# Relative-position attention: a second, row-contiguous copy of the projected keys for the content matmuls of the logits

A Trainium2 kernel in raw Bass, reviewed for correctness before it was run.

## The reference

~~~python
import numpy as np
import jax
import jax.numpy as jnp
def _softmax(x, axis=-1):
    return jax.nn.softmax(x, axis=axis)
def _gelu(x):
    return jax.nn.gelu(x, approximate=True)
def _silu(x):
    return jax.nn.silu(x)
def _sigmoid(x):
    return jax.nn.sigmoid(x)
def _layernorm(x, axis=-1, eps=1e-05):
    m = jnp.mean(x, axis=axis, keepdims=True)
    v = jnp.var(x, axis=axis, keepdims=True)
    return (x - m) / jnp.sqrt(v + eps)
def _scatter_add(tgt, idx, src, axis=0):
    return tgt.at[idx].add(src)
def _segment_sum(src, seg, n):
    return jax.ops.segment_sum(src, seg, n)
kernel_name = 'mk_perceiver_d1_seqx_r2_40a6de'
def setup_inputs(seed: int=0):
    np.random.seed(seed)
    _w = jnp.asarray
    def _rec_inputs():
        import jax
        import jax.numpy as jnp
        _rk = jax.random.key(seed)
        x = -0.0002928 + 1 * jax.random.normal(jax.random.fold_in(_rk, 1), (4, 128, 512), jnp.float32)
        _lenS = 128 - jax.random.randint(jax.random.fold_in(_rk, 7), (4,), 0, max(1, 128 // 4) + 1, jnp.int32)
        _lenS2 = 2048 - jax.random.randint(jax.random.fold_in(_rk, 8), (4,), 0, max(1, 2048 // 4) + 1, jnp.int32)
        _ctx_1024P = jax.random.normal(jax.random.fold_in(_rk, 11), (4, 16, 512), jnp.float32)
        _ctx_1024c = jax.random.dirichlet(jax.random.fold_in(_rk, 511), 0.3 * jnp.ones((16,), jnp.float32), (4, 2048))
        _ctx_1024t = jnp.einsum('bsk,bkd->bsd', _ctx_1024c, _ctx_1024P)
        _ctx_1024t = _ctx_1024t * jax.lax.rsqrt(jnp.mean(jnp.square(_ctx_1024t)) + 1e-12) * 0.953939
        ctx_1024 = -1.39393e-06 + 0.999914 * (_ctx_1024t + 0.3 * jax.random.normal(jax.random.fold_in(_rk, 611), (4, 2048, 512), jnp.float32))
        return (x, ctx_1024)
    x, ctx_1024 = _rec_inputs()
    def _L0_xattn_setup():
        import jax, jax.numpy as jnp
        import numpy as np
        B, S, D, H = (2, 1024, 512, 16)
        DK = D // H
        key = jax.random.key(seed)
        ks = jax.random.split(key, 11)
        s = 1.0 / np.sqrt(D)
        w = lambda k: jax.random.normal(k, (D, D), jnp.float32) * s
        b = lambda k: jax.random.normal(k, (D,), jnp.float32) * s
        return {'query': jax.random.normal(ks[0], (B, S, D), jnp.float32), 'key': jax.random.normal(ks[1], (B, S, D), jnp.float32), 'value': jax.random.normal(ks[2], (B, S, D), jnp.float32), 'Wq': w(ks[3]), 'bq': b(ks[4]), 'Wk': w(ks[5]), 'bk': b(ks[6]), 'Wv': w(ks[7]), 'bv': b(ks[8]), 'Wo': w(ks[9]), 'bo': b(ks[10])}
    _L0_xattn_all = _L0_xattn_setup()
    _L0_xattn_in = {k: v for k, v in _L0_xattn_all.items() if k in ('Wq', 'bq', 'Wk', 'bk', 'Wv', 'bv', 'Wo', 'bo')}
    del _L0_xattn_all
    def _L0_attn_setup():
        import jax, jax.numpy as jnp
        import numpy as np
        N_HEADS = 16
        MAX_DIST = 64
        key = jax.random.key(seed)
        ks = jax.random.split(key, 7)
        B, S, D = (16, 256, 512)
        hd = D // N_HEADS
        num_rel = 2 * MAX_DIST + 1
        s = 0.02
        return {'x': jax.random.normal(ks[0], (B, S, D), dtype=jnp.float32), 'Wq': jax.random.normal(ks[1], (D, D), dtype=jnp.float32) * s, 'Wk': jax.random.normal(ks[2], (D, D), dtype=jnp.float32) * s, 'Wv': jax.random.normal(ks[3], (D, D), dtype=jnp.float32) * s, 'Eq': jax.random.normal(ks[4], (num_rel, hd), dtype=jnp.float32) * s, 'Ek': jax.random.normal(ks[5], (num_rel, hd), dtype=jnp.float32) * s, 'Ev': jax.random.normal(ks[6], (num_rel, hd), dtype=jnp.float32) * s}
    _L0_attn_all = _L0_attn_setup()
    _L0_attn_in = {k: v for k, v in _L0_attn_all.items() if k in ('Wq', 'Wk', 'Wv', 'Eq', 'Ek', 'Ev')}
    del _L0_attn_all
    def _L0_ffn_setup():
        import jax, jax.numpy as jnp
        import numpy as np
        import math
        DIM = 512
        NUM_HEADS = 16
        SHARED_HEADS = 1
        ROUTED_HEADS = 3
        HEAD_DIM = DIM // NUM_HEADS
        B, N = (2, 1024)
        key = jax.random.key(seed)
        ks = jax.random.split(key, 16)
        s = 1.0 / math.sqrt(DIM)
        inp = {'x': jax.random.normal(ks[0], (B, N, DIM), dtype=jnp.float32), 'Wq': jax.random.uniform(ks[1], (DIM, DIM), minval=-s, maxval=s), 'bq': jax.random.uniform(ks[2], (DIM,), minval=-s, maxval=s), 'Wk': jax.random.uniform(ks[3], (DIM, DIM), minval=-s, maxval=s), 'bk': jax.random.uniform(ks[4], (DIM,), minval=-s, maxval=s), 'Wv': jax.random.uniform(ks[5], (DIM, DIM), minval=-s, maxval=s), 'bv': jax.random.uniform(ks[6], (DIM,), minval=-s, maxval=s), 'Wp': jax.random.uniform(ks[7], (DIM, DIM), minval=-s, maxval=s), 'bp': jax.random.uniform(ks[8], (DIM,), minval=-s, maxval=s), 'Wr': jax.random.uniform(ks[9], (NUM_HEADS - SHARED_HEADS, DIM), minval=-s, maxval=s), 'br': jax.random.uniform(ks[10], (NUM_HEADS - SHARED_HEADS,), minval=-s, maxval=s), 'Ws': jax.random.uniform(ks[11], (2, DIM), minval=-s, maxval=s), 'bs': jax.random.uniform(ks[12], (2,), minval=-s, maxval=s), 'temperature': jnp.full((NUM_HEADS, 1, 1), float(np.log(np.expm1(1.0 / 0.24))), dtype=jnp.float32), 'query_embedding': 0.02 * jax.random.normal(ks[13], (NUM_HEADS, 1, HEAD_DIM), dtype=jnp.float32)}
        return inp
    _L0_ffn_all = _L0_ffn_setup()
    _L0_ffn_in = {k: v for k, v in _L0_ffn_all.items() if k in ('Wq', 'bq', 'Wk', 'bk', 'Wv', 'bv', 'Wp', 'bp', 'Wr', 'br', 'Ws', 'bs', 'temperature', 'query_embedding')}
    del _L0_ffn_all
    return {'x': x, 'ctx_1024': ctx_1024, 'L0_xattn_Wq': _L0_xattn_in['Wq'], 'L0_xattn_bq': _L0_xattn_in['bq'], 'L0_xattn_Wk': _L0_xattn_in['Wk'], 'L0_xattn_bk': _L0_xattn_in['bk'], 'L0_xattn_Wv': _L0_xattn_in['Wv'], 'L0_xattn_bv': _L0_xattn_in['bv'], 'L0_xattn_Wo': _L0_xattn_in['Wo'], 'L0_xattn_bo': _L0_xattn_in['bo'], 'L0_attn_Wq': _L0_attn_in['Wq'], 'L0_attn_Wk': _L0_attn_in['Wk'], 'L0_attn_Wv': _L0_attn_in['Wv'], 'L0_attn_Eq': _L0_attn_in['Eq'], 'L0_attn_Ek': _L0_attn_in['Ek'], 'L0_attn_Ev': _L0_attn_in['Ev'], 'L0_ffn_Wq': _L0_ffn_in['Wq'], 'L0_ffn_bq': _L0_ffn_in['bq'], 'L0_ffn_Wk': _L0_ffn_in['Wk'], 'L0_ffn_bk': _L0_ffn_in['bk'], 'L0_ffn_Wv': _L0_ffn_in['Wv'], 'L0_ffn_bv': _L0_ffn_in['bv'], 'L0_ffn_Wp': _L0_ffn_in['Wp'], 'L0_ffn_bp': _L0_ffn_in['bp'], 'L0_ffn_Wr': _L0_ffn_in['Wr'], 'L0_ffn_br': _L0_ffn_in['br'], 'L0_ffn_Ws': _L0_ffn_in['Ws'], 'L0_ffn_bs': _L0_ffn_in['bs'], 'L0_ffn_temperature': _L0_ffn_in['temperature'], 'L0_ffn_query_embedding': _L0_ffn_in['query_embedding']}
def reference(x, ctx_1024, L0_xattn_Wq, L0_xattn_bq, L0_xattn_Wk, L0_xattn_bk, L0_xattn_Wv, L0_xattn_bv, L0_xattn_Wo, L0_xattn_bo, L0_attn_Wq, L0_attn_Wk, L0_attn_Wv, L0_attn_Eq, L0_attn_Ek, L0_attn_Ev, L0_ffn_Wq, L0_ffn_bq, L0_ffn_Wk, L0_ffn_bk, L0_ffn_Wv, L0_ffn_bv, L0_ffn_Wp, L0_ffn_bp, L0_ffn_Wr, L0_ffn_br, L0_ffn_Ws, L0_ffn_bs, L0_ffn_temperature, L0_ffn_query_embedding):
    import jax
    import jax.numpy as jnp
    def _L0_xattn_ref(query, key, value, Wq, bq, Wk, bk, Wv, bv, Wo, bo):
        import jax, jax.numpy as jnp
        import numpy as np
        B, S, D, H = (2, 1024, 512, 16)
        DK = D // H
        Bq, Sq, _ = query.shape
        Sk = key.shape[1]
        q = (query @ Wq + bq).reshape(Bq, Sq, H, DK)
        k = (key @ Wk + bk).reshape(Bq, Sk, H, DK)
        v = (value @ Wv + bv).reshape(Bq, Sk, H, DK)
        scores = jnp.einsum('bqhd,bkhd->hbqk', q, k) / np.sqrt(DK)
        attn = jax.nn.softmax(scores.reshape(H * Bq, Sq, Sk), axis=0).reshape(H, Bq, Sq, Sk)
        out = jnp.einsum('hbqk,bkhd->bqhd', attn, v).reshape(Bq, Sq, H * DK)
        return out @ Wo + bo
    def _L0_attn_ref(x, Wq, Wk, Wv, Eq, Ek, Ev):
        import jax, jax.numpy as jnp
        import numpy as np
        N_HEADS = 16
        MAX_DIST = 64
        B, S, D = x.shape
        H = N_HEADS
        hd = D // H
        r = jnp.arange(S)
        rel = jnp.clip(r[:, None] - r[None, :], -MAX_DIST, MAX_DIST) + MAX_DIST
        def proj(W):
            return jnp.einsum('bsd,de->bse', x, W).reshape(B, S, H, hd).transpose(0, 2, 1, 3)
        q, k, v = (proj(Wq), proj(Wk), proj(Wv))
        a_q = Eq[rel]
        a_k = Ek[rel]
        a_v = Ev[rel]
        content = jnp.einsum('bhld,bhmd->bhlm', q, k)
        rel_k = jnp.einsum('bhld,lmd->bhlm', q, a_k)
        rel_q = jnp.einsum('bhmd,lmd->bhlm', k, a_q)
        pos_pos = jnp.einsum('lmd,lmd->lm', a_q, a_k)
        scale = 1.0 / hd ** 0.5
        logits = (content + rel_k + rel_q + pos_pos) * scale
        attn = jax.nn.softmax(logits, axis=-1)
        out = jnp.einsum('bhlm,bhmd->bhld', attn, v) + jnp.einsum('bhlm,lmd->bhld', attn, a_v)
        return out.transpose(0, 2, 1, 3).reshape(B, S, D)
    def _L0_ffn_ref(x, Wq, bq, Wk, bk, Wv, bv, Wp, bp, Wr, br, Ws, bs, temperature, query_embedding):
        import jax, jax.numpy as jnp
        import numpy as np
        import math
        DIM = 512
        NUM_HEADS = 16
        SHARED_HEADS = 1
        ROUTED_HEADS = 3
        HEAD_DIM = DIM // NUM_HEADS
        B, N = (2, 1024)
        Bsz, Nn, C = x.shape
        H, hd = (NUM_HEADS, HEAD_DIM)
        def heads(W, b):
            y = x @ W.T + b
            return y.reshape(Bsz, Nn, H, hd).transpose(0, 2, 1, 3)
        q = heads(Wq, bq)
        k = heads(Wk, bk)
        v = heads(Wv, bv)
        q_norm = q / jnp.linalg.norm(q, axis=-1, keepdims=True)
        q_scaled = (q_norm + query_embedding[None]) * jax.nn.softplus(temperature)[None]
        attn = jnp.einsum('bhqd,bhkd->bhqk', q_scaled, k) / math.sqrt(hd)
        attn = jax.nn.softmax(attn, axis=-1)
        h = jnp.einsum('bhqk,bhkd->bhqd', attn, v)
        h = h.transpose(0, 2, 1, 3).reshape(Bsz, Nn, C)
        gates = jax.nn.softmax(h @ Wr.T + br, axis=-1)
        _, idx = jax.lax.top_k(gates, ROUTED_HEADS)
        mask = jax.nn.one_hot(idx, H - SHARED_HEADS, dtype=gates.dtype).sum(axis=-2)
        routed_gates = gates * mask * ROUTED_HEADS
        sw = jax.nn.softmax(h @ Ws.T + bs, axis=-1)
        shared_gates = sw * SHARED_HEADS
        weight_0 = sw * 2.0
        shared_gates = weight_0[..., 0:1] * shared_gates
        routed_gates = weight_0[..., 1:2] * routed_gates
        masked_gates = jnp.concatenate([shared_gates, routed_gates], axis=-1)
        out = h * masked_gates.sum(axis=-1, keepdims=True)
        return out @ Wp.T + bp
    x = x + _L0_xattn_ref(_layernorm(x, axis=-1), ctx_1024, ctx_1024, L0_xattn_Wq, L0_xattn_bq, L0_xattn_Wk, L0_xattn_bk, L0_xattn_Wv, L0_xattn_bv, L0_xattn_Wo, L0_xattn_bo)
    x = x + _L0_attn_ref(_layernorm(x, axis=-1), L0_attn_Wq, L0_attn_Wk, L0_attn_Wv, L0_attn_Eq, L0_attn_Ek, L0_attn_Ev)
    x = x + _L0_ffn_ref(_layernorm(x, axis=-1), L0_ffn_Wq, L0_ffn_bq, L0_ffn_Wk, L0_ffn_bk, L0_ffn_Wv, L0_ffn_bv, L0_ffn_Wp, L0_ffn_bp, L0_ffn_Wr, L0_ffn_br, L0_ffn_Ws, L0_ffn_bs, L0_ffn_temperature, L0_ffn_query_embedding)
    return x
_drawn_inputs = setup_inputs
def setup_inputs(seed=0):
    import zlib
    import numpy as np
    out = dict(_drawn_inputs(seed))
    spreads = {'L0_ffn_temperature': (4.151041507720947, 0.6)}
    factors = {'L0_xattn_bo': 24.718,
     'L0_attn_Wq': 8.0,
     'L0_attn_Wk': 8.0,
     'L0_attn_Wv': 2.979,
     'L0_attn_Eq': 64.0,
     'L0_attn_Ek': 64.0,
     'L0_attn_Ev': 64.0,
     'L0_ffn_Wq': 138.682,
     'L0_ffn_bq': 200.0,
     'L0_ffn_Wk': 26.143,
     'L0_ffn_bk': 200.0,
     'L0_ffn_bv': 28.361,
     'L0_ffn_bp': 45.671,
     'L0_ffn_Wr': 200.0,
     'L0_ffn_br': 200.0,
     'L0_ffn_Ws': 8.0,
     'L0_ffn_bs': 200.0,
     'L0_ffn_query_embedding': 89.801}
    for name, (base, spread) in spreads.items():
        noise = np.random.default_rng([zlib.crc32(name.encode()), seed]).standard_normal(out[name].shape)
        drawn = base * np.exp(spread * noise) if base else spread * noise
        out[name] = jnp.asarray(drawn.astype(out[name].dtype))
    for name, factor in factors.items():
        out[name] = (out[name] * factor).astype(out[name].dtype)
    return out
~~~

## The kernel before

This version passed the check below.

Parts that the change does not touch are left out, as marked.

~~~python
from contextlib import ExitStack
import concourse.bass as bass
import numpy as np
from concourse import mybir
F32 = mybir.dt.float32
F32R = mybir.dt.float32r
ACT = mybir.ActivationFunctionType
ALU = mybir.AluOpType
AX = mybir.AxisListType
P = 128
B = 4
D = 512
C = D // P
H = 16
HD = D // H
J = P // HD
G = B * C
SK = 2048
T = SK // P
NR = 15
NG = NR + 2
EPS = 1e-5
LB = 32
LG = P // LB
WIN = P + LB - 1
ROWS = J * WIN
RUN = ROWS - LB + 1
PITCH = ROWS + LB + 4
GROUP = P * PITCH - LB
NROUND = 4 * C
SLOTS = 6
SCALE = float(HD) ** -0.5
def program(nc, a, out):
    with ExitStack() as ctx:
        def sb(name, shape, dt=F32):
            return ctx.enter_context(nc.sbuf_tensor(name, shape, dt))
        def sem(name):
            return ctx.enter_context(nc.semaphore(name))
        x_res = sb("x_res", [P, B, D])
        with ExitStack() as first:
            q_t = first.enter_context(nc.sbuf_tensor("q_t", [P, C, D], F32))
            late = first.enter_context(nc.sbuf_tensor("late", [P, 2, D], F32))
            acc = first.enter_context(nc.sbuf_tensor("acc", [P, 2, D], F32))
            odd_hi = first.enter_context(nc.sbuf_tensor("odd_hi", [P, C, D], F32R))
            odd_lo = first.enter_context(nc.sbuf_tensor("odd_lo", [P, C, D], F32R))
# ... lines 46 to 53 left out
        v_buf = sb("v_buf", [P, 2, B, D])
        extra = sb("extra", [P, 4096])
        bv_all = extra[:, 2048:2560]
        bo_all = extra[:, 2560:3072]
        ev_rel = extra[:, :].rearrange("p (l d) -> p l d", d=HD)
        bias3 = extra[:, 0:3 * D].rearrange("p (n e) -> p n e", n=3)
        ident = sb("ident", [P, P])
        m_all = sb("m_all", [P, P])
# ... lines 62 to 64 left out
        q_add = sb("q_add", [P, C])
        stats = sb("stats", [P, B, 6])
        mean_var = sb("mean_var", [P, B, 2])
        rstd = sb("rstd", [P, B])
        temp = sb("temp", [P, H + C])
        soft = sb("soft", [P, 3, H + C])
        rmax = sb("rmax", [P, B * H])
        rsum = sb("rsum", [P, B * H])
        rinv = sb("rinv", [P, B * H])
        w_gate = sb("w_gate", [P, C, NG])
        b_gate = sb("b_gate", [P, NG])
        gate = sb("gate", [P, B, NG])
        gtmp = sb("gtmp", [P, B, 8])
        eps = gtmp[:, 0, 7:8]
        top8 = sb("top8", [P, B, 8])
        ps = ctx.enter_context(nc.psum_tensor("ps", [P, 8, 512], F32))
        def half(n, lo, hi):
            return s_buf[:, n, lo:hi, :].rearrange("p (c a) q -> p c (a q)", a=4)
        pieces = s_buf[:, :, :, :].rearrange("p n (e a) q -> p n e (a q)", e=8)
        ctx_parts = ((x_hi, x_lo), (odd_hi, odd_lo))
        def v_of(t):
            return v_buf[:, t % 2]
        projections = []
        for n in range(C * T + 3):
            if n < C * T:
                projections.append(("K",) + divmod(n, C))
            if n >= 3:
                projections.append(("V",) + divmod(n - 3, B))
        def k_step(t, i):
            return projections.index(("K", t, i))
        def v_step(t, b):
            return projections.index(("V", t, b))
        POOL_PIECES = 6
        LAST_ORDER = (2, 3, 0, 1)
        def piece(t, p, n=1):
            return pieces[:, t % 2, p:p + n, :]
        y_ln0, y_ln = v_buf[:, 1], v_buf[:, 0]
        def ln_bank(k, b):
            return 4 + b if k == 1 else b
        x_t0, wq_raw, wk_raw, wv_raw = (half(0, 16 * n, 16 * n + 16) for n in range(4))
        pos_w = tab[:, 2, :]
        k_lb = v_buf[:, 0].rearrange("p b n -> p (b n)").rearrange("p (h l b) -> p h l b", h=C, b=B)
        q_lb = k_t[:, :, :].rearrange("p h (l b) -> p h l b", b=B)
        def by_row(t):
            return t.rearrange("p l b -> p b l")
        scratch = nc.dram_tensor("rel_scratch", (2, C, LG * GROUP), F32, kind="Internal").ap()
        ring = blocks[:, :].rearrange("p g j q -> p (g j q)")
        flat = s_buf[:, :, :, :].rearrange("p n h q -> p (n h q)")
        def staged(n):
            base = n % SLOTS * 2 * ROWS
            return ring[:, base:base + 2 * ROWS].rearrange("p (g j w) -> p g j w", g=2, j=J)
        def rows_of(t):
            return t.rearrange("p (b r) -> p b r", b=B)
        def rk_part(u):
            return rows_of(flat[:, u * B * ROWS:(u + 1) * B * ROWS])
        def rq_part(u):
            slot = u % 3
            if slot == 2:
                return rows_of(extra[:, 0:B * ROWS])
            return rows_of(flat[:, (C + slot) * B * ROWS:(C + slot + 1) * B * ROWS])
        def heads(t):
            return t.rearrange("p b (j w) -> p b j w", j=J)[:, :, :, 0:P]
        lg_all = flat[:, 0:G * ROWS].rearrange("p (u b j w) -> p u b j w", u=C, b=B, j=J)[:, :, :, :, 0:P]
        def lg(u):
            return flat[:, u * B * ROWS:(u + 1) * B * ROWS].rearrange("p (n w) -> p n w", w=WIN)[:, :, 0:P]
        ev_rows = v_buf[:, 1]
        def per_head(t, b):
            return t[:, :].rearrange("p (c b j o) -> p b c j o", c=C, b=B, o=1)[:, b].broadcast_to([P, C, J, HD])
        def by_head(t):
            return t.rearrange("p (c j d) -> p c j d", c=C, j=J)
        q3 = s_buf[:, 1, 0:16, :].rearrange("p (b a) n -> p b (a n)", b=B)
        sq3 = s_buf[:, 1, 16:32, :].rearrange("p (b a) n -> p b (a n)", b=B)
        q3_t = s_buf[:, 1, 32:48, :].rearrange("p (c a) n -> p c (a n)", c=C)
        r3 = ps[:, 3, 0:B * H]
        SUMS = 2
        def lg3(u):
            return s_buf[:, 0, u * H:(u + 1) * H, :]
        def probs_t(u):
            return blocks[:, u * B:(u + 1) * B]
        names = """x_in wq_in wk_in wv_in cols_in bv_in bo_in tab_in ctx_in ctx_hi ctx_lo wkv_hi wkv_lo wraw_in wsplit_hi wsplit_lo
            tab_mul ones_done pos_psum pos_done x_hi_done x_lo_done small_in
            ident_done stats_done mv_done eps_done std_done rstd_done ln_done tr_done q_psum qadd_done qblk_done xb_done
            kv_psum kv_evac v_ready s_psum s_evac max_done m_steps m_psum m_sbuf sub_dve sub_pool exp_done
            sum_done z_steps r_sbuf r_psum attn_dve attn_pool av_done late_evac acc_done acc_psum
            wo_psum x1_done
            ev_in kf_evac q2_psum q2_evac k2_psum v2_psum v2_evac rel_psum rq_evac rk_evac
            rel_out_0 rel_out_1 rel_out_2 rel_out_3 rel_out_4 rel_out_5
            rq_in_0 rq_in_1 rq_in_2 rq_in_3 rk_in_0 rk_in_1 rk_in_2 rk_in_3
            lg_psum lg_done max2 sub2 exp2 sum2 rinv2
            at_psum at_done at_dve av2 av2_evac av2_t av2_mul av2_done ev2 ev_t ev_mul x2_done
            soft_a soft_b soft_c soft_d
            b3_in xp_done
            q3_psum q3_bias q3_sq q3_ss q3_rt q3_rn q3_rsp qe_done q3_done q3t_psum q3t_act q3t_dve k3_psum k3_evac v3_psum v3_done
            lg3_psum max3 sub3 exp3 sum3 rinv3 rexp3 rb_psum ot3_done at3_psum at3_done av3 ot3_evac ot3_hi ot3_lo
            g_psum g_bias g_max g_sub g_exp g_top g_steps y_psum fin_done out_done""".split()
        s = {n: sem(n) for n in names}
        block = ctx.enter_context(nc.Block())
        WEIGHTS = [("Wo1", "kv_psum", k_step(T - 1, C - 1) + 1), ("Wk2", "kv_psum", 8 * T), ("Wq2", "wo_psum", B), ("Wv2", "k2_psum", C),
                   ("Wq3", "q2_psum", C), ("Wk3", "v2_psum", B), ("Wv3", "q3_psum", B), ("Wp3", "k3_psum", C)]
        @block.sync
        def _(sp):
            def load(dst, src, name):
                sp.dma_start(dst, src).then_inc(s[name], 16)
            x_rows = a["x"].rearrange("b q e -> q b e")
            load(x_res[:], x_rows, "x_in")
            load(wq_raw, a["Wq1"], "wq_in")
            load(cols[:], a["cols"], "cols_in")
            load(wk_raw, a["Wk1"], "wk_in")
            load(raw[:], a["ctxT"][0], "ctx_in")
            load(tab[:, :, 0:2 * P - 1], a["RelTab"], "tab_in")
            load(wv_raw, a["Wv1"], "wv_in")
            load(bv_all, a["bv1"].partition_broadcast(P), "bv_in")
            load(bo_all, a["bo1"].partition_broadcast(P), "bo_in")
            def ctx_load(t):
                sp.wait_ge(s["ctx_hi"], C * t)
                sp.wait_ge(s["ctx_lo"], C * t)
                load(raw[:], a["ctxT"][t], "ctx_in")
            ctx_load(1)
            load(temp[:, 0:H], a["temp"].partition_broadcast(P), "small_in")
            load(temp[:, H:H + C], a["temp_rows"], "small_in")
            load(w_gate[:], a["Wg"], "small_in")
            load(b_gate[:], a["bg"].partition_broadcast(P), "small_in")
            for t in range(2, T):
                ctx_load(t)
            def weight_load(n):
                if n == 0:
                    sp.wait_ge(s["ctx_hi"], C * T)
                    sp.wait_ge(s["ctx_lo"], C * T)
                else:
                    sp.wait_ge(s["wsplit_lo"], n)
                load(raw[:], a[WEIGHTS[n][0]], "wraw_in")
            def rel_store(n):
                kind = n // 2 % 2
                sp.wait_ge(s["rk_evac" if kind else "rq_evac"], n // 4 * 2 + n % 2 + 1)
                first = (n // 4 + kind * C) * LG * GROUP + 2 * (n % 2) * GROUP
                dst = bass.AP(scratch.tensor, first, [[PITCH, P], [GROUP, 2], [1, ROWS]])
                load(dst, staged(n).rearrange("p g j w -> p g (j w)"), f"rel_out_{n % SLOTS}")
            def rel_load(kind, u):
                for n in (4 * u + 2 * kind, 4 * u + 2 * kind + 1):
                    sp.wait_ge(s[f"rel_out_{n % SLOTS}"], 16 * (n // SLOTS + 1))
                first = (u + kind * C) * LG * GROUP + LB - 1
                rows = bass.AP(scratch.tensor, first, [[B * PITCH - 1, P], [PITCH, B], [1, RUN]])
                dst = rk_part(u) if kind else rq_part(u)
                load(dst[:, :, 0:RUN], rows, f"rk_in_{u}" if kind else f"rq_in_{u}")
            for n in range(4):
                weight_load(n)
# ... lines 211 to 224 left out
            sp.wait_ge(s["lg_psum"], 3)
            load(ev_rel, a["EvRel"], "ev_in")
            weight_load(5)
            sp.wait_ge(s["ev2"], 4)
# ... lines 229 to 236 left out
        def _(pe):
            mm = nc.tensor.matmul
            PARTS = ((0, 0), (0, 1), (1, 0))
            x_parts, w_parts = (x_hi, x_lo), (w_hi, w_lo)
# ... lines 241 to 245 left out
            def proj_t(slot, bank, done, hg, low_ready=None, x_parts=x_parts):
                for n, (u, v) in enumerate(PARTS):
                    if n == 2 and low_ready is not None:
                        pe.wait_ge(s[low_ready[0]], low_ready[1])
                    for c in range(C):
                        last = mm(ps[:, bank, :], w_parts[v][:, slot, c, hg * P:(hg + 1) * P], x_parts[u][:, c, :],
                                  start=n + c == 0, stop=n == 2 and c == C - 1)
                last.then_inc(done, 1)
            def proj_half(slot, bank, done, hg, k):
                terms = [(u, v, c) for u, v in PARTS for c in range(C)]
                for u, v, c in terms[6 * k:6 * k + 6]:
                    last = mm(ps[:, bank, :], w_parts[v][:, slot, c, hg * P:(hg + 1) * P], x_parts[u][:, c, :],
                              start=(u, v, c) == terms[0], stop=(u, v, c) == terms[-1], skip_group_check=True)
                if k == 1:
                    last.then_inc(done, 1)
            def proj_n(slot, bank, done, b, x_parts=x_parts):
                for n, (u, v) in enumerate(PARTS):
                    for c in range(C):
                        last = mm(ps[:, bank, :], x_parts[u][:, c, b * P:(b + 1) * P], w_parts[v][:, slot, c, :],
                                  start=n + c == 0, stop=n == 2 and c == C - 1)
                last.then_inc(done, 1)
            def out_proj1(b):
                for n, c in enumerate(LAST_ORDER):
                    pe.wait_ge(s["x_lo_done"], n + 1)
                    for u, v in PARTS:
                        last = mm(ps[:, b, :], ctx_parts[1][u][:, c, b * P:(b + 1) * P], w_parts[v][:, 0, c, :],
                                  start=n + u + v == 0, stop=n == C - 1 and u == 1)
                last.then_inc(s["wo_psum"], 1)
            def out_proj(slot, bank, done, b, x_parts=x_parts, low_ready=None):
                for n, (u, v) in enumerate(PARTS):
                    if n == 2 and low_ready is not None:
                        pe.wait_ge(s[low_ready], b + 1)
                    for c in range(C):
                        last = mm(ps[:, bank, :], x_parts[u][:, b, c * P:(c + 1) * P], w_parts[v][:, slot, c, :],
                                  start=n + c == 0, stop=n == 2 and c == C - 1)
                last.then_inc(done, 1)
# ... lines 282 to 296 left out
            def score(t, w):
# ... lines 298 to 305 left out
                for b in range(B):
                    for j in range(J):
                        rows, keys = slice(j * HD, (j + 1) * HD), slice(b * P, (b + 1) * P)
                        pair = ps[:, j, :].rearrange("p (i q v) -> p i q v", i=2, v=2)[:, b // 2, :, b % 2]
                        last = mm(pair, k_t[rows, w, keys], q_t[rows, w, keys], start=True, stop=True, skip_group_check=True)
                last.then_inc(s["s_psum"], 1)
            def attend(t, w):
# ... lines 313 to 335 left out
                for b in range(B):
                    for j in range(J):
                        h = w * J + j
                        last = mm(ps[j * HD:(j + 1) * HD, bank, b * P:(b + 1) * P], v_of(t)[:, b, h * HD:(h + 1) * HD],
                                  probs[:, j, b // 2, :, b % 2], start=b == 0 and (t == 0 or w >= 2),
                                  stop=t == T - 1 or w >= 2, skip_group_check=True)
                last.then_inc(s["av_done"], 1)
            pe.wait_ge(s["ident_done"], 2)
            for b in range(B):
                transposes(y_ln0, 0, b)
            pe.wait_ge(s["wq_in"], 16)
            pe.wait_ge(s["x_hi_done"], C)
            for hg in range(C):
                for c in range(C):
                    last = mm(ps[:, hg, :], wq_raw[:, c, hg * P:(hg + 1) * P], x_t0[:, c, :],
                              start=c == 0, stop=c == C - 1)
                last.then_inc(s["q_psum"], 1)
            pe.wait_ge(s["tab_mul"], 1)
            pe.wait_ge(s["ones_done"], 1)
            mm(ps[:, 5, 0:2 * P - 1], r_all[0:HD, :], pos_w[0:HD, 0:2 * P - 1], start=True,
               stop=True).then_inc(s["pos_psum"], 1)
            for t in range(T):
                for w in range(C):
                    project_k(t, w)
                    if t >= 2:
                        attend(t - 2, w)
                    if C * t + w >= 3:
                        project_v(*divmod(C * t + w - 3, B))
                    score(t, w)
            for w in range(C):
                if w < 3:
                    project_v(T - 1, w + 1)
                attend(T - 2, w)
            for w in LAST_ORDER:
                attend(T - 1, w)
            weight_ready(0)
            for b in range(B):
                out_proj1(b)
                if b >= 2:
                    transposes(y_ln, 1, b - 2)
            for b in range(2, B):
                transposes(y_ln, 1, b)
            weight_ready(1)
            pe.wait_ge(s["x_hi_done"], 3 * C)
            def keys2(hg, k):
                if hg == 0 and k == 1:
                    pe.wait_ge(s["x_lo_done"], 2 * C)
                if k == 0 and hg > 0:
                    pe.wait_ge(s["kf_evac"], hg)
                proj_half(1, 4, s["k2_psum"], hg, k)
            def queries2(hg, k):
                if k == 0 and hg > 0:
                    pe.wait_ge(s["q2_evac"], hg)
                if k == 0 and hg == 0:
                    weight_ready(2)
                proj_half(0, 5, s["q2_psum"], hg, k)
            def relative(n):
                hg, kind, part = n // 4, n // 2 % 2, n % 2
                rows_lb, table = (q_lb, 0) if kind else (k_lb, 1)
                if n == 0:
                    pe.wait_ge(s["x1_done"], B)
                elif n % 4 in (1, 2):
                    pe.wait_ge(s["rq_evac"], 2 * hg + n % 4)
                else:
                    pe.wait_ge(s["rk_evac"], 2 * ((n - 1) // 4) + (1 if n % 4 == 3 else 2))
                if part == 0:
                    pe.wait_ge(s["q2_evac" if kind else "kf_evac"], hg + 1)
                for g in (2 * part, 2 * part + 1):
                    for j in range(J):
                        rows = slice(j * HD, (j + 1) * HD)
                        group = rows_lb[rows, hg, g * LB:(g + 1) * LB, :].rearrange("p l b -> p (l b)")
                        window = P - LB * (g + 1)
                        last = mm(ps[:, j, g % 2 * WIN:(g % 2 + 1) * WIN], group, tab[rows, table, window:window + WIN],
                                  start=True, stop=True, skip_group_check=True)
                last.then_inc(s["rel_psum"], 1)
            def values2(b, bank):
                if b == 0:
                    weight_ready(3)
                if b < 2:
                    pe.wait_ge(s["rk_evac"], 2 * C)
                else:
                    pe.wait_ge(s["at_done"], B + b - 1)
                proj_n(1, bank, s["v2_psum"], b)
            def logits(u):
                pe.wait_ge(s[f"rq_in_{u}"], 16)
                if u == 0:
                    pe.wait_ge(s["kf_evac"], C)
                    pe.wait_ge(s["q2_evac"], C)
                else:
                    pe.wait_ge(s["lg_done"], u)
                for j in range(J):
                    for b in range(B):
                        mm(ps[:, 4 + j, b * P:(b + 1) * P], heads(rq_part(u))[:, b, j, :], ident[:],
                           start=b == 0, stop=False, is_transpose=True, skip_group_check=True)
                for b in range(B):
                    for j in range(J):
                        rows = slice(j * HD, (j + 1) * HD)
                        last = mm(ps[:, 4 + j, b * P:(b + 1) * P], q_lb[rows, u, :, b], k_lb[rows, u, :, b],
                                  start=False, stop=True, skip_group_check=True)
                last.then_inc(s["lg_psum"], 1)
            def attention_t(u):
                base = 0 if u < 2 else 4
                if u < C - 1:
                    pe.wait_ge(s["exp2"], u + 1)
                if u == 0:
                    pe.wait_ge(s["v2_evac"], 2)
                elif u == 2:
                    pe.wait_ge(s["lg_done"], C)
                for b in range(B):
                    if u == 1:
                        pe.wait_ge(s["at_done"], b + 1)
                    if u == C - 1:
                        pe.wait_ge(s["at_dve"], b + 1)
                        pe.wait_ge(s["exp2"], C + b)
                    for j in range(J):
                        last = nc.tensor.transpose(ps[:, base + b, j * P:(j + 1) * P], lg_all[:, u, b, j, :], ident[:])
                    last.then_inc(s["at_psum"], 1)
            for k in range(2):
                keys2(0, k)
            for k in range(2):
                queries2(0, k)
                relative(k)
            for hg in range(1, C):
                for k in range(2):
                    keys2(hg, k)
                    relative(4 * hg - 2 + k)
                for k in range(2):
                    queries2(hg, k)
                    relative(4 * hg + k)
            logits(0)
            for n in range(14, 16):
                relative(n)
            logits(1)
            values2(0, 0)
            logits(2)
            values2(1, 1)
            attention_t(0)
            logits(3)
            attention_t(1)
            attention_t(2)
            values2(2, 0)
            values2(3, 1)
            attention_t(3)
            pe.wait_ge(s["v2_evac"], B)
            for hg in range(C):
                if hg < 2:
# ... lines 482 to 484 left out
                for b in range(B):
                    if hg == C - 1:
                        pe.wait_ge(s["at_done"], 2 * B + b + 1)
                    for j in range(J):
                        part = slice((hg * J + j) * HD, (hg * J + j + 1) * HD)
                        last = mm(ps[j * HD:(j + 1) * HD, b, hg * P:(hg + 1) * P], v_buf[:, 1, b, part],
                                  probs_t(hg)[:, b, j, :], start=hg == 0, stop=hg == C - 1, skip_group_check=True)
                    if hg == C - 1:
                        last.then_inc(s["av2"], 1)
            def attended_t(b):
# ... lines 495 to 497 left out
                last.then_inc(s["av2_t"], 1)
            pe.wait_ge(s["ev_in"], 16)
            for bank in range(4):
                if bank == 1:
                    for b in range(B):
                        attended_t(b)
                for n in range(8):
                    for i in range(4):
                        l = i * HD + bank * 8 + n
                        last = mm(ps[i * HD:(i + 1) * HD, 4 + bank, n * 64:(n + 1) * 64], ev_rel[:, l, :],
                                  blocks[:, :, :, l].rearrange("p (u b) j -> p b u j", u=C), start=n == 0, stop=n == 7,
                                  skip_group_check=True)
# ... lines 510 to 538 left out
            def logits3(u):
# ... lines 540 to 545 left out
                for b in range(B):
                    for j in range(J):
                        rows = slice(j * HD, (j + 1) * HD)
                        cols_b = slice(b * P, (b + 1) * P)
                        last = mm(ps[:, j, cols_b], q3_t[rows, u, cols_b], k_t[rows, u, cols_b], start=True, stop=True,
                                  skip_group_check=True)
                last.then_inc(s["lg3_psum"], 1)
# ... lines 553 to 562 left out
            def values3_sum(u):
# ... lines 564 to 567 left out
                for b in range(B):
                    for j in range(J):
                        h = u * J + j
                        last = mm(ps[j * HD:(j + 1) * HD, b, u * P:(u + 1) * P], v_buf[:, 1, b, h * HD:(h + 1) * HD],
                                  probs_t(u)[:, b, j, :], start=u == 0, stop=u == C - 1, skip_group_check=True)
                    if u == C - 1:
                        last.then_inc(s["av3"], 1)
            def gates(b):
                pe.wait_ge(s["ot3_done"], b + 1)
                for hg in range(C):
                    last = mm(ps[:, 4 + b, 0:NG], k_t[:, b, hg * P:(hg + 1) * P], w_gate[:, hg, :],
                              start=hg == 0, stop=hg == C - 1)
                last.then_inc(s["g_psum"], 1)
# ... lines 581 to 622 left out
        def _(act):
# ... lines 624 to 631 left out
            def ctx_split(t, b):
                if b == 0:
                    act.wait_ge(s["ctx_in"], 16 * t + 16)
                if t >= 2:
                    act.wait_ge(s["kv_psum"], v_step(t - 2, b) + 1)
                rows = slice(b * P, (b + 1) * P)
                copy(ctx_parts[t % 2][0][:, :, rows], raw[:, :, rows]).then_inc(s["ctx_hi"], 1)
            def k_copy(t, i):
                act.wait_ge(s["kv_psum"], k_step(t, i) + 1)
# ... lines 641 to 688 left out
            EXPS_EARLY = ((), (1, 2, 3), (5, 6), ())
            EXPS_LATE = ((0,), (4,), (7,), ())
# ... lines 691 to 748 left out
            def keys2(hg):
                act.wait_ge(s["k2_psum"], hg + 1)
                copy(by_row(k_lb[:, hg]), ps[:, 4, :].rearrange("p (b l) -> p b l", b=B)).then_inc(s["kf_evac"], 1)
            def queries2(hg):
                act.wait_ge(s["q2_psum"], hg + 1)
                copy(by_row(q_lb[:, hg]), ps[:, 5, :].rearrange("p (b l) -> p b l", b=B)).then_inc(s["q2_evac"], 1)
            def relative(n):
                act.wait_ge(s["rel_psum"], n + 1)
                if n >= SLOTS:
                    act.wait_ge(s[f"rel_out_{n % SLOTS}"], 16 * (n // SLOTS))
                copy(staged(n), ps[:, 0:J, 0:2 * WIN].rearrange("p j (g w) -> p g j w", g=2)).then_inc(s["rk_evac"], 1)
            def values2(b, bank):
                act.wait_ge(s["v2_psum"], b + 1)
                copy(v_buf[:, 1, b, :], ps[:, bank, :]).then_inc(s["v2_evac"], 1)
            def exp2(u):
                act.wait_ge(s["sub2"], u + 1)
                if u < C - 1:
                    nc.scalar.activation(lg(u), lg(u), ACT.Exp, scale=SCALE).then_inc(s["exp2"], 1)
                    return
                for b in range(B):
                    for n in range(b * J, b * J + J):
# ... lines 770 to 823 left out
            def exp3(u):
                act.wait_ge(s["sub3"], u + 1)
                if u >= SUMS:
                    nc.scalar.activation(lg3(u), lg3(u), ACT.Exp, scale=SCALE).then_inc(s["exp3"], 1)
                    return
                for n in range(H):
                    last = nc.scalar.activation(lg3(u)[:, n, :], lg3(u)[:, n, :], ACT.Exp, scale=SCALE,
# ... lines 831 to 866 left out
        def _(pool):
# ... lines 868 to 876 left out
            def ctx_split(t, b):
                pool.wait_ge(s["ctx_hi"], B * t + b + 1)
                rows = slice(b * P, (b + 1) * P)
                hi, lo = ctx_parts[t % 2]
                pool.tensor_tensor(lo[:, :, rows], raw[:, :, rows], hi[:, :, rows],
                                   ALU.subtract).then_inc(s["ctx_lo"], 1)
            def weight_lo(n):
                pool.wait_ge(s["wsplit_hi"], n + 1)
                pool.tensor_tensor(w_lo[:, n % 2], raw[:], w_hi[:, n % 2], ALU.subtract).then_inc(s["wsplit_lo"], 1)
            def spread(t, n):
                return t[:, :].rearrange("p (o q u) -> p o q u", o=1, u=1).broadcast_to([P, n, P, 2])
            def pairs(t, p, n):
                return piece(t, p, n).rearrange("p e (u q v) -> p (e u) q v", q=P, v=2)
            def subtract(t):
                pool.wait_ge(s["m_sbuf"], t + 1)
# ... lines 892 to 945 left out
        def _(dve):
# ... lines 947 to 978 left out
            for b in range(B):
                dve.wait_ge(s["ctx_hi"], b + 1)
                rows = slice(b * P, (b + 1) * P)
                tt(x_lo[:, :, rows], raw[:, :, rows], x_hi[:, :, rows], ALU.subtract).then_inc(s["ctx_lo"], 1)
            dve.wait_ge(s["wkv_hi"], 2)
            tt(w_lo[:, 1], wv_raw, w_hi[:, 1], ALU.subtract).then_inc(s["wkv_lo"], 1)
# ... lines 985 to 989 left out
            m_ps, r_ps = ps[:, 5, 0:P], ps[:, 5, P:2 * P]
            m_next, z_next = (extra[:, 2 * n * P:(2 * n + 2) * P].rearrange("p (k q) -> p k q", k=2) for n in range(2))
            m_wide = m_ps.rearrange("p (o q u) -> p o q u", o=1, u=1)
            r_wide = r_ps.rearrange("p (o q u) -> p o q u", o=1, u=1)
            def pairs(t, p, n):
                return piece(t, p, n).rearrange("p e (u q v) -> p (e u) q v", q=P, v=2)
            def over_pairs(t, p, n):
                return piece(t, p, n).rearrange("p e (u q v) -> p q (e u) v", q=P, v=2)
            def maximum(t, k):
                dve.wait_ge(s["s_evac"], 8 * t + 2 * k + 2)
# ... lines 1000 to 1078 left out
                dve.wait_ge(s["x1_done"], b + 1)
            for b in range(B):
                residual1(b)
                moments(1, b)
                if b >= 1:
                    normalised(1, b - 1)
                if b >= 2:
                    split_lo(1, b - 2)
            normalised(1, B - 1)
            for b in range(B - 2, B):
                split_lo(1, b)
            dve.wait_ge(s["soft_c"], 1)
            nc.vector.scalar_tensor_tensor(soft[:, 0], temp[:], 0.0, soft[:, 2], ALU.max, ALU.add).then_inc(s["soft_d"], 1)
            dve.wait_ge(s["soft_d"], 1)
            tt(cols[:, 3, :], cols[:, 3, :], soft[:, 0, H:H + C], ALU.mult).then_inc(s["qe_done"], 1)
            def relative(n):
                dve.wait_ge(s["rel_psum"], n + 1)
                if n >= SLOTS:
                    dve.wait_ge(s[f"rel_out_{n % SLOTS}"], 16 * (n // SLOTS))
                for g in range(2):
                    window = P - LB * (n % 2 * 2 + g + 1)
                    p_w = pos_w[:, window:window + WIN].rearrange("p (o w) -> p o w", o=1).broadcast_to([P, J, WIN])
                    done = tt(staged(n)[:, g], ps[:, 0:J, g * WIN:(g + 1) * WIN], p_w, ALU.add)
                done.then_inc(s["rq_evac"], 1)
            def keys(t, b):
                return t[:, b * H:(b + 1) * H].rearrange("p (h o) -> p h o", o=1).broadcast_to([P, H, P])
            def add2(u):
                dve.wait_ge(s["lg_psum"], u + 1)
                dve.wait_ge(s[f"rk_in_{u}"], 16)
                part = heads(rk_part(u))
                tt(part, ps[:, 4:8, :].rearrange("p j (b m) -> p b j m", b=B), part, ALU.add).then_inc(s["lg_done"], 1)
            def softmax2(u):
                dve.wait_ge(s["lg_done"], u + 1)
                nc.vector.tensor_reduce(rmax[:, u * H:(u + 1) * H], lg(u), AX.X, ALU.max).then_inc(s["max2"], 1)
                dve.wait_ge(s["max2"], u + 1)
                if u < C - 1:
                    tt(lg(u), lg(u), keys(rmax, u), ALU.subtract).then_inc(s["sub2"], 1)
                    return
                top = rmax[:, u * H:(u + 1) * H]
                nc.vector.tensor_scalar(top, top, -SCALE, None, ALU.mult).then_inc(s["sub2"], 1)
            def total2(u):
                dve.wait_ge(s["exp2"], u + 1 if u < C - 1 else C - 1 + B)
                nc.vector.tensor_reduce(rsum[:, u * H:(u + 1) * H], lg(u), AX.X, ALU.add).then_inc(s["sum2"], 1)
            for hg in range(C):
                relative(4 * hg)
                relative(4 * hg + 1)
            add2(0)
            softmax2(0)
            add2(1)
            softmax2(1)
            add2(2)
            softmax2(2)
            total2(0)
            add2(3)
            softmax2(3)
            for b in range(B):
                dve.wait_ge(s["at_psum"], 2 * B + b + 1)
                nc.vector.tensor_copy(probs_t(2)[:, b],
                                      ps[:, 4 + b, :].rearrange("p (j l) -> p j l", j=J)).then_inc(s["at_dve"], 1)
            for u in range(1, C):
                total2(u)
            dve.wait_ge(s["sum2"], C)
            nc.vector.reciprocal(rinv[:], rsum[:]).then_inc(s["rinv2"], 1)
            dve.wait_ge(s["rinv2"], 1)
            for b in range(B):
                dve.wait_ge(s["av2_t"], b + 1)
                tt(by_head(ps[:, b, :]), by_head(ps[:, b, :]), per_head(rinv, b), ALU.mult).then_inc(s["av2_mul"], 1)
                dve.wait_ge(s["av2_mul"], b + 1)
                tt(x_res[:, b, :], ps[:, b, :], x_res[:, b, :], ALU.add).then_inc(s["av2_done"], 1)
            def ev_transpose(b):
                if b == 0:
                    dve.wait_ge(s["ev2"], 4)
                cols_ev = ps[:, 4:8, :].rearrange("p a n -> p (a n)").rearrange("p (l n) -> p n l", l=HD)
                nc.vector.transpose(ev_rows[:, b, :].rearrange("p (n d) -> p n d", d=HD),
                                    cols_ev[:, b * H:(b + 1) * H, :]).then_inc(s["ev_t"], 1)
            def residual2(b):
                dve.wait_ge(s["av2_done"], b + 1)
                dve.wait_ge(s["ev_mul"], b + 1)
                tt(x_res[:, b, :], x_res[:, b, :], ev_rows[:, b, :], ALU.add).then_inc(s["x2_done"], 1)
                dve.wait_ge(s["x2_done"], b + 1)
            ev_transpose(0)
            ev_transpose(1)
            for b in range(B):
                residual2(b)
                moments(2, b)
                if b + 2 < B:
                    ev_transpose(b + 2)
                if b >= 1:
# ... lines 1167 to 1286 left out
def kernel(**inputs):
# ... lines 1288 to 1290 left out
    def chunks(w):
        return w.reshape(C, P, -1).transpose(1, 0, 2)
    rel = np.clip(np.arange(P)[:, None] - np.arange(P)[None, :], -64, 64) + 64
    span = np.arange(2 * P - 1)
    arrays = {
# ... lines 1296 to 1303 left out
        "RelTab": np.tile(np.stack([f["L0_attn_Ek"][np.clip(127 - span, -64, 64) + 64].T,
# ... lines 1305 to 1316 left out
    aps = {k: nc.dram_tensor("in_" + k, v.shape, mybir.dt.from_np(v.dtype), kind="ExternalInput").ap()
           for k, v in arrays.items()}
    out = nc.dram_tensor("out", (B, P, D), F32, kind="ExternalOutput").ap()
    program(nc, aps, out)
    r = run_bass_kernel_spmd(nc, [{"in_" + k: v for k, v in arrays.items()}], core_ids=[0])
    return r.results[0]["out"]
~~~

## The change

The content term of the second block's logits streamed its keys from `k_lb`, where batch is innermost and each operand steps four elements. The change has VectorE make a contiguous copy of each key projection, `k_rows(hg)`, straight from PSUM bank 4, while ScalarE goes on filling `k_lb` for the relative-position matmuls. The copies live in unused tails of `extra` and `flat`. A new semaphore, `kr_evac`, holds back both the reuse of bank 4 and the first logits.

~~~diff
--- before.py
+++ after.py
@@ -104,8 +104,11 @@
         x_t0, wq_raw, wk_raw, wv_raw = (half(0, 16 * n, 16 * n + 16) for n in range(4))
         pos_w = tab[:, 2, :]
         k_lb = v_buf[:, 0].rearrange("p b n -> p (b n)").rearrange("p (h l b) -> p h l b", h=C, b=B)
         q_lb = k_t[:, :, :].rearrange("p h (l b) -> p h l b", b=B)
+        def k_rows(hg):
+            spare, at = (extra, B * ROWS) if hg < 2 else (flat, 6 * B * ROWS)
+            return spare[:, at + hg % 2 * D:at + hg % 2 * D + D]
         def by_row(t):
             return t.rearrange("p l b -> p b l")
         scratch = nc.dram_tensor("rel_scratch", (2, C, LG * GROUP), F32, kind="Internal").ap()
         ring = blocks[:, :].rearrange("p g j q -> p (g j q)")
@@ -146,9 +149,9 @@
             ident_done stats_done mv_done eps_done std_done rstd_done ln_done tr_done q_psum qadd_done qblk_done xb_done
             kv_psum kv_evac v_ready s_psum s_evac max_done m_steps m_psum m_sbuf sub_dve sub_pool exp_done
             sum_done z_steps r_sbuf r_psum attn_dve attn_pool av_done late_evac acc_done acc_psum
             wo_psum x1_done
-            ev_in kf_evac q2_psum q2_evac k2_psum v2_psum v2_evac rel_psum rq_evac rk_evac
+            ev_in kf_evac kr_evac q2_psum q2_evac k2_psum v2_psum v2_evac rel_psum rq_evac rk_evac
             rel_out_0 rel_out_1 rel_out_2 rel_out_3 rel_out_4 rel_out_5
             rq_in_0 rq_in_1 rq_in_2 rq_in_3 rk_in_0 rk_in_1 rk_in_2 rk_in_3
             lg_psum lg_done max2 sub2 exp2 sum2 rinv2
             at_psum at_done at_dve av2 av2_evac av2_t av2_mul av2_done ev2 ev_t ev_mul x2_done
@@ -381,8 +384,9 @@
                 if hg == 0 and k == 1:
                     pe.wait_ge(s["x_lo_done"], 2 * C)
                 if k == 0 and hg > 0:
                     pe.wait_ge(s["kf_evac"], hg)
+                    pe.wait_ge(s["kr_evac"], hg)
                 proj_half(1, 4, s["k2_psum"], hg, k)
             def queries2(hg, k):
                 if k == 0 and hg > 0:
                     pe.wait_ge(s["q2_evac"], hg)
@@ -418,9 +422,9 @@
                 proj_n(1, bank, s["v2_psum"], b)
             def logits(u):
                 pe.wait_ge(s[f"rq_in_{u}"], 16)
                 if u == 0:
-                    pe.wait_ge(s["kf_evac"], C)
+                    pe.wait_ge(s["kr_evac"], C)
                     pe.wait_ge(s["q2_evac"], C)
                 else:
                     pe.wait_ge(s["lg_done"], u)
                 for j in range(J):
@@ -429,9 +433,10 @@
                            start=b == 0, stop=False, is_transpose=True, skip_group_check=True)
                 for b in range(B):
                     for j in range(J):
                         rows = slice(j * HD, (j + 1) * HD)
-                        last = mm(ps[:, 4 + j, b * P:(b + 1) * P], q_lb[rows, u, :, b], k_lb[rows, u, :, b],
+                        last = mm(ps[:, 4 + j, b * P:(b + 1) * P], q_lb[rows, u, :, b],
+                                  k_rows(u)[rows, b * P:(b + 1) * P],
                                   start=False, stop=True, skip_group_check=True)
                 last.then_inc(s["lg_psum"], 1)
             def attention_t(u):
                 base = 0 if u < 2 else 4
@@ -1118,9 +1123,13 @@
                 nc.vector.tensor_scalar(top, top, -SCALE, None, ALU.mult).then_inc(s["sub2"], 1)
             def total2(u):
                 dve.wait_ge(s["exp2"], u + 1 if u < C - 1 else C - 1 + B)
                 nc.vector.tensor_reduce(rsum[:, u * H:(u + 1) * H], lg(u), AX.X, ALU.add).then_inc(s["sum2"], 1)
+            def key_rows(hg):
+                dve.wait_ge(s["k2_psum"], hg + 1)
+                nc.vector.tensor_copy(k_rows(hg), ps[:, 4, :]).then_inc(s["kr_evac"], 1)
             for hg in range(C):
+                key_rows(hg)
                 relative(4 * hg)
                 relative(4 * hg + 1)
             add2(0)
             softmax2(0)
~~~

## The check

The check is the build for the chip, then a run in the instruction-level simulator with its race detector on. The run must end, and the outputs must be finite and agree with the reference within bounds. The ways it can end:

A. it passes
B. a data race: two accesses to the same memory (SBUF, PSUM or DRAM) that nothing orders, a PSUM bank conflict among them
C. a semaphore race: a wait that different increments can meet, or an increment or clear that is not ordered with a wait and can change what the wait sees
D. deadlock or hang: instructions wait on each other for ever, whether the build finds the cycle, the simulator stops, or the run times out
E. NaN or inf turns up in an output or on the way
F. wrong values: finite, but they differ from the reference by more than the check allows
G. a read of memory that was never written or still holds another tile's data, or an access out of bounds
H. the build refuses the kernel: no space, an operand or instruction that the hardware rules do not allow, or a check of the builder such as low-precision accumulation
I. the chip stops the program with an error

## The review, before the run

**Space.** `ROWS` = 4·159 = 636, so `B * ROWS` = 2544.
- `k_rows(0)` and `k_rows(1)` take `extra[2544:3568]` of 4096 columns.
- `k_rows(2)` and `k_rows(3)` take `flat[15264:16288]` of 16384. `rk_part` ends at 10176, and the two flat slots of `rq_part` end at 15264.
- `rq_part(2)` is `extra[:, 0:2544]` and stops where the key rows begin. There is no overlap or overrun.

**Old tenants.**
- Columns 2544:3072 of `extra` held the end of `bv_all` and all of `bo_all`. Their uses feed V and x1. Both precede the layer norm that feeds `k2_psum`, so the waits order them transitively. The readers themselves are left out.
- The tail of `flat` held probabilities of tile 15. PE reads them in `attend(T - 1, w)`, earlier in its own stream than the increments of `k2_psum`.

**New tenants.** `load(ev_rel, ...)` overwrites all of `extra` after `sp.wait_ge(s["lg_psum"], 3)`. By then `logits(0)` and `logits(1)` have read their rows. Rows 2 and 3 lie outside `lg_all`, which ends at 10176, and outside `q3`, `sq3` and `q3_t`, which end at 14336.

**Layout and dtype.** `ps[:, 4, :]` has columns b·128 + l, and `k_lb` was filled from the same "(b l)" view. `k_rows(u)[rows, b * P:(b + 1) * P]` therefore equals the old `k_lb[rows, u, :, b]`. `extra` is F32. `flat` and `extra` already serve as interchangeable transpose inputs against `ident`.

**Counts.**
- `kr_evac` rises once per hg, four times in all. `keys2(hg, 0)` waits for hg and `logits(0)` waits for 4.
- Dropping `kf_evac` ≥ 4 from `logits(0)` is safe. `relative(12)` already waited for it on PE, so ScalarE's last read of bank 4 is finished before the transposes write there.

**Deadlock.** VectorE stops at `key_rows(hg)` until `k2_psum` reaches hg + 1. Before PE delivers k2 number 2 it needs `kr_evac` 1, `rq_evac` 2 (for `relative(2)`) and ScalarE's evacuations. VectorE has already given both of its counts from the hg = 0 trip. For k2 number 3 it needs `kr_evac` 2 and `rq_evac` 4, again supplied by the previous trip. Nothing circular appears.

**Bank 4: the place that deserves the least trust.** PE's write is ordered against both readers, but the two readers are not ordered against each other. ScalarE runs
`act.wait_ge(s["k2_psum"], hg + 1)` then `copy(by_row(k_lb[:, hg]), ps[:, 4, :]...)`.
VectorE runs
`dve.wait_ge(s["k2_psum"], hg + 1)` then `nc.vector.tensor_copy(k_rows(hg), ps[:, 4, :])`.

Both wait for the same increment. Neither waits for the other's `kf_evac` or `kr_evac`. Both cover 512 columns on all 128 partitions.

In the hg = 0 trip VectorE has only two small operations after `split_lo`, while PE still has matmuls to finish. Both engines can therefore start on the same increment, each with a read of several hundred nanoseconds.

These are two reads, so no value is at risk in an ordinary memory model. The Trainium skill's page "PSUM — Partial Sum Buffer" states that any two different engines in one bank and quadrant collide, a ScalarE read with a VectorE read included, and that colliding readers mostly get wrong data.

The visible older code keeps the two engines apart. In `relative`, PE serialises the VectorE and ScalarE turns. `attention_t(2)` is evacuated by VectorE alone in banks 4 to 7, and PE waits for `at_dve` before reusing them. No visible line shows concurrent reads of one bank passing the check.

The remaining doubt is whether the detector counts two reads of a bank as a conflict. If it counts only pairs with a write, every other suspicion is closed and the change passes. Making `key_rows` wait for `kf_evac` ≥ hg + 1 would remove the question.

**Numerics.** The same fp32 values feed the same matmuls, so nothing changes.

Chances: A 0.39, B 0.53, C 0.01, D 0.02, E 0.005, F 0.015, G 0.01, H 0.015, I 0.005.

Forecast: B

## The result

The version failed with a data race.

~~~text
PsumBankConflict: PSUM bank conflict (core 0): Activation READ(ps) and the earlier DVE READ(ps) both use PSUM bank 4, partitions 0-31, and nothing orders them: the earlier instruction is DVE instruction #368 and engine Activation is only synchronized with DVE instructions through #365. Two engines may not access one 2048-byte PSUM bank within the same 32-partition quadrant at the same time, reads included and whether or not their bytes overlap (here partitions 0-127 on DVE and 0-127 on Activation): the bank is one single-ported RAM per partition and the hardware does not arbitrate. On trn2 the NEFF runs to completion and NRT reports TRAINIUM_NC_ERROR_TYPE_PSUM_COLLISION (NRT_EXEC_COMPLETED_WITH_ERR, code 1004), a colliding read can return corrupted data and a colliding Activation or DVE write is mostly dropped; measured for every pairing of a PE write, an Activation read or write and a DVE read or write in one block, clean across quadrants and across banks. Order the two with a semaphore wait, or put them on different banks. (neuron-cc's scheduler fences such pairs, in a pass concourse does not run; Tile serializes the accesses to each PSUM bank.)
Prior Instruction I-8378 : DVE TensorCopy wait:S[k2_psum]>=1 out=[dt.float32@extra_set+2544:[[4096, 128], [1, 512]]] in=[dt.float32@ps_set+2048:[[4096, 128], [1, 512]]]  update:S[kr_evac]++1
Current Instruction I-6827 : ACT TensorCopy wait:S[k2_psum]>=1 out=[dt.float32@v_buf_set:[[4096, 128], [1, 4], [4, 128]]] in=[dt.float32@ps_set+2048:[[4096, 128], [1, 512]]]  update:S[kf_evac]++1
~~~

## The repair

A later version passed the same check. Against the failing version:

~~~diff
--- before.py
+++ after.py
@@ -1119,19 +1119,19 @@
                 if u < C - 1:
                     tt(lg(u), lg(u), keys(rmax, u), ALU.subtract).then_inc(s["sub2"], 1)
                     return
                 top = rmax[:, u * H:(u + 1) * H]
                 nc.vector.tensor_scalar(top, top, -SCALE, None, ALU.mult).then_inc(s["sub2"], 1)
             def total2(u):
                 dve.wait_ge(s["exp2"], u + 1 if u < C - 1 else C - 1 + B)
                 nc.vector.tensor_reduce(rsum[:, u * H:(u + 1) * H], lg(u), AX.X, ALU.add).then_inc(s["sum2"], 1)
             def key_rows(hg):
-                dve.wait_ge(s["k2_psum"], hg + 1)
+                dve.wait_ge(s["kf_evac"], hg + 1)
                 nc.vector.tensor_copy(k_rows(hg), ps[:, 4, :]).then_inc(s["kr_evac"], 1)
             for hg in range(C):
                 key_rows(hg)
                 relative(4 * hg)
                 relative(4 * hg + 1)
             add2(0)
             softmax2(0)
             add2(1)
             softmax2(1)
~~~

## Why

**The fault.** The change gives PSUM bank 4 a second reader and orders it only against PE. VectorE's new copy is

`dve.wait_ge(s["k2_psum"], hg + 1)`
`nc.vector.tensor_copy(k_rows(hg), ps[:, 4, :]).then_inc(s["kr_evac"], 1)`

ScalarE's existing copy is

`act.wait_ge(s["k2_psum"], hg + 1)`
`copy(by_row(k_lb[:, hg]), ps[:, 4, :]...).then_inc(s["kf_evac"], 1)`

Both start on the same increment. Neither waits for `kr_evac` or `kf_evac` of the other, so either may run first, or both at once.

**How the message comes about.** Both reported instructions carry `wait:S[k2_psum]>=1`, which is hg = 0.
- The operands agree. The input `ps_set+2048` is column 4·512, the start of bank 4.
- The VectorE output `extra_set+2544` is `k_rows(0)`, since `B * ROWS` = 4·636 = 2544. The ScalarE output at the start of `v_buf_set` is `k_lb[:, 0]`.
- Each reads 512 columns on 128 partitions, so they share the bank in all four quadrants.

The detector says ScalarE is synchronised with VectorE only through #365, while the read is #368. That fits the code. PE waits for `x_lo_done` 2·C in `keys2(0, 1)` before it increments `k2_psum`, so ScalarE inherits VectorE's last `split_lo`, if that raises `x_lo_done` (its body is left out), and nothing later.

If waits take no number of their own, the `scalar_tensor_tensor`, the `tt` that raises `qe_done` and the copy would be #366, #367 and #368. The numbering rule is not shown.

The same pair of lines serves the other three trips. The report names only the first.

**The repair.** One line changes: `key_rows` now waits for `kf_evac` ≥ hg + 1. ScalarE raises `kf_evac` with the copy itself, and that copy has waited for `k2_psum` ≥ hg + 1. The one wait therefore covers both the matmul's result and the end of ScalarE's read.

The opposite direction was already closed. For hg < 3, ScalarE's next read of bank 4 needs `k2_psum` ≥ hg + 2. PE gives that only after `pe.wait_ge(s["kr_evac"], hg)` in the next `keys2`, and so after VectorE's read. After the last trip, PE's next write to the bank, in `logits(0)`, waits for `kr_evac` ≥ C.

This is a cure and not a silenced check. The two reads are now in sequence on every trip, and the later version passed.

The placement of `k_rows`, the new operand in `logits`, the new semaphore name and the changed waits on PE have nothing to do with the fault, and the repair keeps them all. With the repair, `kr_evac` ≥ hg implies `kf_evac` ≥ hg, so the older `kf_evac` wait in `keys2` looks redundant. Removing it is not run.

**Not settled.** No timing is shown, so neither the gain from contiguous keys nor the cost of two evacuations in sequence is known. The report shows missing order, not how long the reads overlapped.

## On a chip

Yes, it could do harm: the Trainium skill's page "PSUM — Partial Sum Buffer" reports that a ScalarE read overlapping a VectorE read in one bank and quadrant raised a collision error on every measured execute and that colliding readers mostly got wrong data. Here that could corrupt both `k_lb` and `k_rows`, with status 1004 at the end or, near the edge of an overlap, without it. It rests on that page and the tool message; this kernel was not run on a chip, and whether the two reads meet in time there is not shown.

## The review in hindsight

The forecast and the cause were both right. The deciding step was to treat bank 4 as having two readers and to ask about the pair: "PE's write is ordered against both readers, but the two readers are not ordered against each other." The review quoted both waits on `k2_psum` and saw that each read spans the whole bank. It also took the rule on reads from the skill page, where an ordinary memory model would have let two reads pass.

The order it proposed, `key_rows` waiting for `kf_evac` ≥ hg + 1, is the line the later version uses. Its closed points on space, counts and deadlock agree with that version, which passed with the placement and the counts unchanged and one wait in `key_rows` replaced.

The open point was whether the detector counts two reads, and it kept 0.39 on a pass for that reason. The tool answers it with "reads included".

## What to carry to other kernels

When a change adds a second reader to a PSUM bank, check the order between the two readers as well as each reader against the matmul. Two engines released by the same semaphore value are not ordered by it, and on PSUM even two unordered reads by different engines in one bank and quadrant conflict. The cure here was a chain: the second reader waits for the count that the first reader's copy raises, and the next writer is held behind both. Check both directions, this trip's reads against each other and the later reader against the next trip's first read.
